# A change to a kernel

A Trainium2 kernel in raw Bass. Each change is traced through the code before it is run; then its result is given, and at the end why.

## The inputs

From the reference program:

~~~python
kernel_name = 'mk_metaformer_d2_conv_nhwc256_r4_bad007'
~~~

The reference program's inputs, by name, type and shape:

~~~text
x: float32 [32, 16, 16, 64]
L0_conv_W_in: float32 [64, 168]
L0_conv_dt_bias: float32 [8]
L0_conv_A_log: float32 [8]
L0_conv_D_param: float32 [8]
L0_conv_ln_gamma: float32 [128]
L0_conv_ln_beta: float32 [128]
L0_conv_W_out: float32 [128, 64]
L0_ffn_gate_w: float32 [64, 8]
L0_ffn_gate_b: float32 [8]
L0_ffn_W1: float32 [8, 64, 128]
L0_ffn_b1: float32 [8, 128]
L0_ffn_W2: float32 [8, 128, 64]
L0_ffn_b2: float32 [8, 64]
L1_conv_gamma_k: float32 [1, 1, 8, 64]
L1_conv_gamma_s: float32 [3, 3, 64, 1]
L1_conv_beta: float32 [64]
L1_conv_beta_outside: float32 [64]
L1_conv_gamma_outside: float32 [64]
L1_ffn_Wg: float32 [64, 8]
L1_ffn_bg: float32 [8]
L1_ffn_W1: float32 [8, 64, 256]
L1_ffn_b1: float32 [8, 256]
L1_ffn_W2: float32 [8, 256, 64]
L1_ffn_b2: float32 [8, 64]
~~~

## The kernel

This version passes the check below. Parts that the changes do not touch are left out, as marked.

~~~python
from contextlib import ExitStack
import numpy as np
import concourse.bass as bass
from concourse import mybir
F32 = mybir.dt.float32
F16 = mybir.dt.float16
ACT = mybir.ActivationFunctionType
ALU = mybir.AluOpType
AX = mybir.AxisListType.X
P = 128
IMAGES, SIDE, C = 32, 16, 64
PIX = SIDE * SIDE
IPG = 4
GROUPS = IMAGES // IPG
TOK = IPG * PIX
T = TOK // P
HALF = TOK // 2
E = 8
PAIRS = E // 2
INNER, STATE, HEADS = 128, 16, 8
HDIM = INNER // HEADS
PROJ = INNER + 2 * STATE + HEADS
# ... lines 23 to 25 left out
WS = 16.0
class Count:
    def __init__(self, sem, per):
        self.sem, self.per = sem, per
    def at(self, g, k=None):
        return g * self.per + (self.per if k is None else k)
SLOTS = E * sum(CHUNKS)
# ... lines 33 to 63 stand in the diff
    return moe_start(0, g) - AB_LEAD
def cd_start(g):
    return moe_start(0, g) + E * CHUNKS[0] + LAG + 2
def final_slots(layer, g, at):
    m = moe_start(layer, g)
    return m + at["final"][2 * layer], m + at["final"][2 * layer + 1]
def walk(moe, final, ab, cd, at, store=None):
    for slot in range(ab_start(0), moe_start(1, GROUPS - 1) + 2 * SLOTS):
# ... lines 72 to 76 left out
        for g in range(GROUPS):
# ... lines 78 to 80 left out
                        final((layer, g), half)
            if store and slot == moe_start(1, g) + STORE_AT:
                store(g)
            for stage, start, table in ((ab, ab_start(g), at["ab"]), (cd, cd_start(g), at["cd"])):
                for step, s in table.items():
# ... lines 86 to 92 stand in the diff
    ORDER = sorted(((l, g) for l in range(2) for g in range(GROUPS)), key=lambda m: moe_start(*m))
    POS = {m: n for n, m in enumerate(ORDER)}
    CHUNK_BASE = {}
    n = 0
    for m in ORDER:
        CHUNK_BASE[m] = n
        n += E * CHUNKS[m[0]]
    with ExitStack() as ctx:
        def sb(name, shape, dt=F32):
            return ctx.enter_context(nc.sbuf_tensor(name, shape, dt))
# ... lines 103 to 106 left out
        def count(name, per):
            return Count(sem(name), per)
        ident16 = sb("ident16", [P, P], F16)
        ident32 = sb("ident32", [P, P])
        fold = sb("fold", [P, C])
        neg_half = sb("neg_half", [P, T])
        iota_m8 = sb("iota_m8", [P, E])
        win_f = sb("win_f", [P, PROJ])
        win = sb("win", [P, 2, PROJ], F16)
# ... lines 116 to 122 stand in the diff
        ones = sb("ones", [P, P])
        out_bias = sb("out_bias", [P, C])
        dtb = sb("dtb", [P, HEADS])
        alog = sb("alog", [P, HEADS])
        expa = sb("expa", [P, HEADS])
        dpar = sb("dpar", [P, HEADS])
        gw_f = [sb(f"gw_f{l}", [P, E]) for l in range(2)]
        gw = [sb(f"gw{l}", [P, 2, E], F16) for l in range(2)]
        gb = [sb(f"gb{l}", [P, E]) for l in range(2)]
        NC = [E * c for c in CHUNKS]
        w1 = [sb(f"w1_{l}", [P, 2, NC[l], P], F16) for l in range(2)]
# ... lines 134 to 142 left out
        X0b = sb("X0b", [P, T, C])
        X1 = [sb(f"X1_{i}", [P, T, C]) for i in range(2)]
# ... lines 145 to 157 left out
        xsplit_b = sb("xsplit_b", [P, T, 2 * C], F16)
        xsplit = sb("xsplit", [P, T, 2 * C], F16)
        xsplit2 = sb("xsplit2", [P, T, 2 * C], F16)
        stat = {L: sb(f"stat_{L}", [P, 4, T]) for L in "anbcd"}
        xTa = sb("xTa", [P, TOK], F16)
        xT = [[sb(f"xT{l}_{i}", [P, TOK], F16) for i in range(2)] for l in range(2)]
        proj = sb("proj", [P, T, PROJ])
# ... lines 165 to 176 stand in the diff
        wTs = [sb(f"wTs{l}", [E * T, P]) for l in range(2)]
        WB = [sb(f"WB{l}", [P, PAIRS, TOK]) for l in range(2)]
        H = sb("H", [P, RING, TOK])
        w1_f = H[:, 0:2, :].rearrange("p n h -> p (n h)")
        w1_f1 = H[:, 2:4, :].rearrange("p n h -> p (n h)")
        ACC = [sb(f"ACC{l}", [P, TOK]) for l in range(2)]
        YW = sb("YW", [P, 4, HALF])
        PAD = sb("PAD", [P, 2 * SIDE + 3, SIDE + 2])
        nacc = sb("nacc", [P, 2 * SIDE + 2, SIDE])
        xg = sb("xg", [P, 2, PIX])
        zT = sb("zT", [P, 2, PIX])
        scratch = [[nc.dram_tensor(f"w_scratch{l}_{i}", [E, TOK], F32).ap() for i in range(2)] for l in range(2)]
        hP = [psum(f"hP{i}", [P, TOK]) for i in range(2)]
        yP = [psum(f"yP{i}", [P, HALF]) for i in range(2)]
        sA = psum("sA", [P, HALF])
        sC = psum("sC", [P, HALF])
        sA16 = sA[:, :].bitcast(F16)
        sC16 = sC[:, :].bitcast(F16)
        loaded = {which: sem(f"loaded_{which}") for which in LOADS}
        w1_loaded = sem("w1_loaded")
        mix_loaded = sem("mix_loaded")
        zeroed = sem("zeroed")
        ident_made = sem("ident_made")
        prep = sem("prep")
# ... lines 201 to 225 stand in the diff
        gv = [count(f"gv{l}", GV) for l in range(2)]
        ge = [count(f"ge{l}", 1) for l in range(2)]
        wtr = [count(f"wtr{l}", 1) for l in range(2)]
        wts = [count(f"wts{l}", 1) for l in range(2)]
        w_out = [[sem(f"w_out{l}_{i}") for i in range(2)] for l in range(2)]
        w_in = [[sem(f"w_in{l}_{i}") for i in range(2)] for l in range(2)]
        x2b = count("x2b", 1)
        ctr = count("ctr", 1)
        sqT = count("sqT", 4)
        cmm = count("cmm", 1)
        tap = count("tap", 9)
        nact = count("nact", 2)
# ... lines 238 to 255 left out
        def y_unit(m, s):
            n = s - LAG
            if not 0 <= n < E * CHUNKS[m[0]]:
                return None
            j, r = divmod(n, 2 * CHUNKS[m[0]])
# ... lines 261 to 267 stand in the diff
            uses = sorted(uses, key=lambda u: u[0])
            return {u[1:]: b[1:] for b, u in zip(uses, uses[1:])}
        BEFORE_A = previous((ab_start(g) + PE_AT["ab"][k], k, g) for g in range(GROUPS) for k in A_USES)
        BEFORE_C = previous([(cd_start(g) + PE_AT["cd"][at], k, g) for g in range(GROUPS) for k, at in C_USES.items()]
                            + [(final_slots(l, g, PE_AT)[h] - 0.5, ("fin", l, h), g) for g in range(GROUPS) for l in range(2)
                               for h in range(2)])
        def a_read(name, g):
            if (name, g) not in BEFORE_A:
# ... lines 276 to 283 stand in the diff
            if (name, g) not in BEFORE_C:
                return zeroed, 1
            name, g = BEFORE_C[(name, g)]
            if name[0] == "fin":
                return fin, 2 * POS[(name[1], g)] + name[2] + 1
            count, k = {"turn_c": (sqT, 4), "pool": (tap, 2), "turn_u": (cz, 2), "turn_d": (trS["d"], 1),
                        "gate": (gv[1], 1), "send": (wts[1], 1)}[name]
            return count.sem, count.at(g, k)
# ... lines 292 to 299 left out
        def per_tile(ap, width):
            return ap.unsqueeze(2).to_broadcast([P, T, width])
        def per_col(ap, n, width):
            return ap.unsqueeze(1).to_broadcast([P, n, width])
        LN = {
            "a": dict(x=X0, c=xcen, q=xsq, n=xnrm, s=xsplit, w=C, eps=1e-6),
# ... lines 306 to 316 stand in the diff
        block = ctx.enter_context(nc.Block())
        @block.sync
        def _(sp):
            def rep(ap):
                return ap.partition_broadcast(P)
            def both_halves(dst, src):
                return [(dst[half * C:half * C + C], src) for half in range(2)]
            def load(which, pairs):
                assert len(pairs) == LOADS[which]
                for dst, src in pairs:
                    sp.dma_start(dst, src).then_inc(loaded[which], 16)
# ... lines 328 to 364 left out
            def ab(g, k):
                if k == "decay" and g + 1 < GROUPS:
                    if g >= 1:
                        sp.wait_ge(x0b.sem, x0b.at(g - 1))
                        sp.wait_ge(ln_v["a"].sem, ln_v["a"].at(g - 1, 2))
# ... lines 370 to 383 left out
        def _(pool):
# ... lines 385 to 391 left out
            pool.tensor_tensor(fold[:, :], ident32[:, 0:C], ident32[:, C:2 * C], ALU.add).then_inc(ident_made, 1)
            def variance(L, g):
                d, st = LN[L], stat[L]
                pool.wait_ge(ln_v[L].sem, ln_v[L].at(g, 3))
                if L == "a" and g == 0:
                    pool.wait_ge(zeroed, 5)
                pool.tensor_scalar(st[:, 2, :], st[:, 1, :], 1.0 / d["w"], d["eps"], ALU.mult, ALU.add)\
                    .then_inc(ln_p[L].sem, 1)
                pool.wait_ge(ln_p[L].sem, ln_p[L].at(g, 1))
                pool.tensor_tensor(st[:, 3, :], st[:, 2, :], neg_half[:, :], ALU.pow).then_inc(ln_p[L].sem, 1)
            def lo_part(L, g):
                hi, lo = parts(L)
                pool.wait_ge(ln_v[L].sem, ln_v[L].at(g, 5))
                pool.tensor_tensor(lo, LN[L]["n"][:, :, :], hi, ALU.subtract).then_inc(ln_lo[L].sem, 1)
            def ab(g, k):
                if k == "sums_a":
# ... lines 408 to 423 stand in the diff
                    if g >= 1:
                        pool.wait_ge(x1v.sem, x1v.at(g - 1))
# ... lines 426 to 435 stand in the diff
                if k == "sums_c":
                    variance("c", g)
                elif k == "norm_c":
                    if g >= 1:
                        pool.wait_ge(cz.sem, cz.at(g - 1))
                    pool.wait_ge(fin, 2 * (POS[(0, g)] + 1))
                    if g == 0:
                        pool.wait_ge(loaded["conv1"], 16 * LOADS["conv1"])
                    pool.tensor_tensor(X2b[:, :, :], X2[g % 2][:, :, :], per_col(bo_rep[:, :], T, C), ALU.add)\
                        .then_inc(x2b.sem, 1)
                elif k == "scale":
# ... lines 447 to 452 left out
            def moe(m, s):
                unit = y_unit(m, s - 2)
                l = m[0]
                if unit and unit[0] >= 1 and unit[2] == CHUNKS[l] - 1:
                    j, hf, _ = unit
                    u = 8 * POS[m] + 2 * j + hf
                    cols = slice(hf * HALF, (hf + 1) * HALF)
# ... lines 460 to 462 left out
                    pool.tensor_tensor(ACC[l][:, cols], ACC[l][:, cols], YW[:, u % 4, :], ALU.add).then_inc(summed, 1)
# ... lines 464 to 470 left out
        def _(act):
            act.wait_ge(loaded["in"], 16 * LOADS["in"])
# ... lines 473 to 478 left out
            def squares(L, g):
                d = LN[L]
                act.wait_ge(ln_v[L].sem, ln_v[L].at(g, 2))
                nc.scalar.activation(d["q"][:, :, :], d["c"][:, :, :], ACT.Square).then_inc(ln_s[L].sem, 1)
            def evacuate_T(L, g, src, dst, k=None):
                act.wait_ge(tr[L].sem, tr[L].at(g, k))
                nc.scalar.activation(dst, src, ACT.Copy).then_inc(trS[L].sem, 1)
            def gate_exp(l, g):
                act.wait_ge(gv[l].sem, gv[l].at(g, 3))
                exp_ln_tables()
                nc.scalar.activation(gt[l][:, 2], gt[l][:, 1], ACT.Exp).then_inc(ge[l].sem, 1)
            def gate_evac(l, g, src):
# ... lines 491 to 493 left out
                nc.scalar.activation(wTs[l][:, :], src[0:E * T, 0:P], ACT.Copy).then_inc(wts[l].sem, 1)
            def ab(g, k):
                if k == "sums_a":
                    squares("a", g)
                elif k == "turn_a":
                    evacuate_T("a", g, sA16, xTa[:, :])
                elif k in ("proj0", "proj1", "proj2"):
                    n = int(k[-1])
                    tiles = slice(3 * n, min(3 * n + 3, T))
                    cols = (tiles.stop - tiles.start) * PROJ
                    act.wait_ge(pj.sem, pj.at(g, n + 1))
                    nc.scalar.activation(proj[:, tiles, :].rearrange("p t n -> p (t n)"), sA[:, 0:cols], ACT.Copy,
# ... lines 506 to 526 stand in the diff
                    if g >= 2:
                        act.wait_ge(h_ready, CHUNK_BASE[(0, g - 2)] + E)
                    evacuate_T("b", g, sA16, xT[0][g % 2][:, :])
                elif k == "top2":
                    gate_exp(0, g)
                elif k == "send":
                    gate_evac(0, g, sA)
            def cd(g, k):
                if k == "sums_c":
                    squares("c", g)
                elif k == "turn_c":
                    act.wait_ge(ctr.sem, ctr.at(g))
                    if g == 0:
                        act.wait_ge(zeroed, 2)
                        act.wait_ge(loaded["conv1"], 16 * LOADS["conv1"])
                    for q in range(2):
                        nc.scalar.activation(
                            pixels[:, q].rearrange("p r (c k) -> p k r c", k=2),
                            sC[:, q * 256:(q + 1) * 256].rearrange("p (k r c) -> p k r c", k=2, c=SIDE // 2),
                            ACT.Square).then_inc(sqT.sem, 1)
                    for q in range(2):
                        nc.scalar.activation(
                            xg[:, q].rearrange("p (n k) -> p k n", k=2),
                            sC[:, q * 256:(q + 1) * 256].rearrange("p (k n) -> p k n", k=2),
                            ACT.Copy, scale=go_col[:, 0:1]).then_inc(sqT.sem, 1)
                elif k == "norms":
                    act.wait_ge(tap.sem, tap.at(g))
                    exp_ln_tables()
                    nc.scalar.activation(norms, norms, ACT.Ln, bias=nbias[:, 0:1]).then_inc(nact.sem, 1)
                    act.wait_ge(nact.sem, nact.at(g, 1))
                    nc.scalar.activation(norms, norms, ACT.Exp, scale=-0.5).then_inc(nact.sem, 1)
# ... lines 558 to 569 left out
            def moe(m, s):
                l, g = m
                ch = CHUNKS[l]
                if s < E * ch:
# ... lines 574 to 576 left out
                    if n == 0:
                        act.wait_ge(prep, PREP["experts1"])
                        act.wait_ge(loaded["experts0"], 16 * LOADS["experts0"])
# ... lines 580 to 586 left out
                    nc.scalar.activation(H[:, s % RING, :], hP[s % 2][:, :], ACT.Gelu,
                                         bias=b1[l][:, e * ch + c:e * ch + c + 1], scale=1.0 / WS)\
# ... lines 589 to 591 left out
        def _(pe):
            pe.wait_ge(ident_made, 5)
            def transposes16(L, g, dst, src, after, k=None):
                for sm, v in after:
                    pe.wait_ge(sm, v)
                for t in range(T):
                    mm = nc.tensor.transpose(dst[:, t * P:(t + 1) * P], src(t), ident16[:, :])
                mm.then_inc(tr[L].sem, 1)
            def gate_product(l, g, ps, src):
                if g == 0:
                    pe.wait_ge(prep, PREP[f"experts{l}"])
                pe.wait_ge(trS[("b", "d")[l]].sem, trS[("b", "d")[l]].at(g))
                for t in range(T):
                    for s in range(2):
                        mm = nc.tensor.matmul(ps[:, t * E:(t + 1) * E], src[:, t * P:(t + 1) * P], gw[l][:, s, :],
                                              start=(s == 0), stop=(s == 1))
                mm.then_inc(gmm[l].sem, 1)
            def gate_transpose(l, g, ps):
                pe.wait_ge(gv[l].sem, gv[l].at(g))
                nc.tensor.transpose(ps[0:E * T, 0:P], wgt[l][:, :, :], ident32[:, :]).then_inc(wtr[l].sem, 1)
            def ab(g, k):
                if k == "turn_a":
                    after = [a_read(k, g)]
                    transposes16("a", g, sA16, lambda t: xsplit[:, t, :],
                                 after + [(ln_lo["a"].sem, ln_lo["a"].at(g))])
                elif k in ("proj0", "proj1", "proj2"):
                    n = int(k[-1])
                    pe.wait_ge(*a_read(k, g))
                    if k == "proj0" and g == 0:
                        pe.wait_ge(prep, PREP["in"])
                    pe.wait_ge(trS["a"].sem, trS["a"].at(g))
                    for t in range(3 * n, min(3 * n + 3, T)):
                        for s in range(2):
                            mm = nc.tensor.matmul(sA[:, (t - 3 * n) * PROJ:(t - 3 * n + 1) * PROJ],
                                                  xTa[:, t * P:(t + 1) * P], win[:, s, :],
                                                  start=(s == 0), stop=(s == 1))
                    mm.then_inc(pj.sem, 1)
                elif k == "c_cols":
                    pe.wait_ge(*a_read(k, g))
                    for s in range(2):
                        for hf in range(2):
                            mm = nc.tensor.matmul(sA[32 * hf:32 * hf + 32, :], win_c[:, s, :],
                                                  xTa[:, hf * HALF:(hf + 1) * HALF], start=(s == 0), stop=(s == 1))
                    mm.then_inc(ct.sem, 1)
                    if g == 0:
                        pe.wait_ge(prep, PREP["out"])
                        nc.tensor.matmul(sC[:, 0:C], bet_rep[:, :], wout_f[:, :], start=True, stop=True)\
                            .then_inc(bias_mm, 1)
                elif k == "state":
                    pe.wait_ge(*a_read(k, g))
                    pe.wait_ge(ctC.sem, ctC.at(g))
                    pe.wait_ge(dtv.sem, dtv.at(g))
                    for m in range(IPG):
                        b = 32 * (m // 2)
                        for t in range(2):
                            mm = nc.tensor.matmul(sA[b:b + 32, (m % 2) * INNER:(m % 2 + 1) * INNER],
                                                  proj[:, 2 * m + t, INNER:INNER + 2 * STATE], Vs[:, 2 * m + t, :],
                                                  start=(t == 0), stop=(t == 1))
                    mm.then_inc(kv.sem, 1)
# ... lines 651 to 674 stand in the diff
                                 [a_read(k, g), (ln_lo["b"].sem, ln_lo["b"].at(g))])
                elif k == "gate":
                    pe.wait_ge(*a_read(k, g))
                    gate_product(0, g, sA, xT[0][g % 2])
                elif k == "send":
                    pe.wait_ge(*a_read(k, g))
                    gate_transpose(0, g, sA)
            def cd(g, k):
                if k == "turn_c":
# ... lines 684 to 686 left out
                    pe.wait_ge(ln_v["c"].sem, ln_v["c"].at(g))
                    for n in range(4):
                        mm = nc.tensor.transpose(sC[:, n * P:(n + 1) * P], xnrm2[:, 2 * n:2 * n + 2, :], ident32[:, :])
                    mm.then_inc(ctr.sem, 1)
# ... lines 691 to 695 left out
                elif k == "turn_u":
                    pe.wait_ge(*c_read("turn_u", g))
                    pe.wait_ge(nsc.sem, nsc.at(g))
                    for q in range(2):
                        for kk in range(2):
                            src = zT[:, q, kk::2]
                            n = 2 * q + kk
                            mm = nc.tensor.transpose(sC[:, n * P:(n + 1) * P], src, ident32[:, :])
                    mm.then_inc(utr.sem, 1)
                elif k == "turn_d":
                    transposes16("d", g, sC16, lambda t: xsplit2[:, t, :],
                                 [c_read("turn_d", g), (ln_lo["d"].sem, ln_lo["d"].at(g))])
                elif k == "gate":
                    pe.wait_ge(*c_read("gate", g))
                    gate_product(1, g, sC, xT[1][g % 2])
                elif k == "send":
                    pe.wait_ge(*c_read("send", g))
                    gate_transpose(1, g, sC)
            def moe(m, s):
                l, g = m
                ch = CHUNKS[l]
                if s < E * ch:
                    n = CHUNK_BASE[m] + s
                    if s == 0:
                        pe.wait_ge(trS["bd"[l]].sem, trS["bd"[l]].at(g))
# ... lines 721 to 725 left out
                    for sp in range(2):
                        for hf in range(2):
                            for b in range(2):
                                mm = nc.tensor.matmul(hP[s % 2][b * C:(b + 1) * C, hf * HALF:(hf + 1) * HALF],
# ... lines 730 to 734 left out
                if unit:
                    j, hf, c = unit
                    u = 8 * POS[m] + 2 * j + hf
                    if g == 0 and j == 0 and hf == 0 and c == 0:
                        pe.wait_ge(loaded[f"experts{l}"], 16 * LOADS[f"experts{l}"])
# ... lines 740 to 742 left out
                    for a in range(2):
                        mm = nc.tensor.matmul(yP[hf][a * C:(a + 1) * C, :], w2[l][:, (2 * j + a) * ch + c, :],
                                              H[:, (2 * ch * j + 2 * c + a) % RING, hf * HALF:(hf + 1) * HALF],
                                              start=(c == 0), stop=(c == ch - 1))
                    if c == ch - 1:
                        mm.then_inc(y_ready, 1)
            def final(m, half):
# ... lines 750 to 752 left out
                for t in range(4):
                    col = (4 * half + t) * P
                    mm = nc.tensor.matmul(sC[:, t * C:(t + 1) * C], ACC[l][:, col:col + P], fold[:, :],
                                          start=True, stop=True)
                mm.then_inc(ftr, 1)
            walk(moe, final, ab, cd, PE_AT)
        @block.vector
        def _(dve):
            v = nc.vector
            steps = [0]
            def did(ins):
                ins.then_inc(prep, 1)
                steps[0] += 1
# ... lines 766 to 768 left out
            v.memset(ones[:, :], 1.0).then_inc(zeroed, 1)
            v.memset(neg_half[:, :], -0.5).then_inc(zeroed, 1)
# ... lines 771 to 774 left out
            def split(dst_hi, dst_lo, src):
                did(v.tensor_scalar(dst_hi, src, WS, None, ALU.mult))
                dve.wait_ge(prep, steps[0])
                did(v.scalar_tensor_tensor(out=dst_lo, in0=src, scalar=WS, in1=dst_hi, op0=ALU.mult,
                                           op1=ALU.subtract))
            flat = [w1[l][:, :, :, :].rearrange("p s n h -> p s (n h)") for l in range(2)]
            def prepare(which):
                if which == "in":
                    dve.wait_ge(loaded["in"], 16 * LOADS["in"])
                    split(win[:, 0, :], win[:, 1, :], win_f[:, :])
                    dve.wait_ge(prep, steps[0])
                    did(v.tensor_copy(win_c[:, :, 0:STATE], win[:, :, INNER + STATE:INNER + 2 * STATE]))
                elif which == "out":
# ... lines 788 to 795 stand in the diff
                elif which == "experts0":
                    dve.wait_ge(loaded["experts0"], 16 * LOADS["experts0"])
                    split(gw[0][:, 0, :], gw[0][:, 1, :], gw_f[0][:, :])
                    split(flat[0][:, 0], flat[0][:, 1], w1_f[:, 0:NC[0] * P])
                elif which == "experts1":
                    dve.wait_ge(loaded["experts1"], 16 * LOADS["experts1"])
                    split(gw[1][:, 0, :], gw[1][:, 1, :], gw_f[1][:, :])
                    dve.wait_ge(w1_loaded, 32)
                    split(flat[1][:, 0], flat[1][:, 1], w1_f1[:, :])
                    dve.wait_ge(loaded["conv1"], 16 * LOADS["conv1"])
                    did(v.tensor_scalar(nbias[:, :], nbias[:, :], 1e-6, None, ALU.add))
                assert steps[0] == PREP[which]
            def centre(L, g, waits):
                d, st = LN[L], stat[L]
                xin = d["x"][g % 2]
                for sm, val in waits:
                    dve.wait_ge(sm, val)
                v.tensor_reduce(st[:, 0, :], xin[:, :, :], AX, ALU.add).then_inc(ln_v[L].sem, 1)
                dve.wait_ge(ln_v[L].sem, ln_v[L].at(g, 1))
                v.scalar_tensor_tensor(out=d["c"][:, :, :], in0=per_tile(st[:, 0, :], d["w"]), scalar=-1.0 / d["w"],
                                       in1=xin[:, :, :], op0=ALU.mult, op1=ALU.add).then_inc(ln_v[L].sem, 1)
            def square_sum(L, g):
                dve.wait_ge(ln_s[L].sem, ln_s[L].at(g))
                v.tensor_reduce(stat[L][:, 1, :], LN[L]["q"][:, :, :], AX, ALU.add).then_inc(ln_v[L].sem, 1)
            def normalise(L, g, waits):
                d = LN[L]
                dve.wait_ge(ln_p[L].sem, ln_p[L].at(g))
                for sm, val in waits:
                    dve.wait_ge(sm, val)
                if L == "c":
                    for q in range(2):
                        t4 = slice(4 * q, 4 * q + 4)
                        v.tensor_tensor(xnrm2[:, t4, :].rearrange("p (k m) c -> p m k c", k=2),
                                        xcen2[:, t4, :].rearrange("p (m k) c -> p m k c", k=2),
                                        stat[L][:, 3, t4].rearrange("p (m k) -> p m k", k=2).unsqueeze(3)
                                        .to_broadcast([P, 2, 2, C]), ALU.mult).then_inc(ln_v[L].sem, 1)
                    return
                v.tensor_tensor(d["n"][:, :, :], d["c"][:, :, :], per_tile(stat[L][:, 3, :], d["w"]), ALU.mult)\
                    .then_inc(ln_v[L].sem, 1)
                dve.wait_ge(ln_v[L].sem, ln_v[L].at(g, 4))
                v.tensor_copy(parts(L)[0], d["n"][:, :, :]).then_inc(ln_v[L].sem, 1)
                if L in "bd":
                    hi, lo = parts(L)
                    dve.wait_ge(ln_v[L].sem, ln_v[L].at(g, 5))
                    v.tensor_tensor(lo, d["n"][:, :, :], hi, ALU.subtract).then_inc(ln_lo[L].sem, 1)
            def top2(l, g, ps):
                G, S, c = gt[l], gs[l], gv[l]
                def after(k):
# ... lines 844 to 872 left out
                v.tensor_tensor(G[:, 8], iota, per_tile(S[:, 3], E), ALU.is_equal).then_inc(c.sem, 1)
                after(12)
                v.tensor_tensor(G[:, 9], G[:, 4], G[:, 8], ALU.add).then_inc(c.sem, 1)
            def gate_weights(l, g):
                G, S, c = gt[l], gs[l], gv[l]
                def after(k):
# ... lines 879 to 881 left out
                v.tensor_tensor(G[:, 10], G[:, 2], G[:, 9], ALU.mult).then_inc(c.sem, 1)
                after(14)
                v.tensor_reduce(S[:, 4], G[:, 2] if l == 0 else G[:, 10], AX, ALU.add).then_inc(c.sem, 1)
# ... lines 885 to 889 left out
            def ab(g, k):
                if k == "centre_a":
                    waits = [(x_loaded[g % 2], 16 * (g // 2 + 1))]
                    if g >= 1:
                        waits.append((trS["a"].sem, trS["a"].at(g - 1)))
                    centre("a", g, waits)
# ... lines 896 to 901 left out
                elif k == "decay":
                    dve.wait_ge(pjS.sem, pjS.at(g))
                    if g == 0:
                        prepare("out")
                    if g >= 1:
                        dve.wait_ge(kv.sem, kv.at(g - 1))
# ... lines 908 to 912 left out
                elif k == "values":
                    if g == 0:
                        prepare("bias")
                        dve.wait_ge(prep_act, 1)
                    dve.wait_ge(dts.sem, dts.at(g))
                    v.scalar_tensor_tensor(out=zdt[:, 4], in0=zdt[:, 0], scalar=0.0, in1=zdt[:, 3], op0=ALU.max,
                                           op1=ALU.add).then_inc(dtv.sem, 1)
                    dve.wait_ge(dtv.sem, dtv.at(g, 3))
                    v.scalar_tensor_tensor(out=zdt[:, 1], in0=zdt[:, 4], scalar=-1.0, in1=per_col(expa[:, :], T, HEADS),
                                           op0=ALU.mult, op1=ALU.mult).then_inc(dtv.sem, 1)
                    dve.wait_ge(dtv.sem, dtv.at(g, 4))
                    v.tensor_tensor(Vs[:, :, :].rearrange("p t (h d) -> p t h d", h=HEADS),
# ... lines 925 to 955 stand in the diff
                    if g >= 1:
                        waits.append((trS["b"].sem, trS["b"].at(g - 1)))
                    centre("b", g, waits)
                elif k == "sums_b":
                    square_sum("b", g)
                elif k == "norm_b":
                    normalise("b", g, [])
                elif k == "top2":
                    if g == 0:
                        prepare("experts1")
                    top2(0, g, sA)
                elif k == "weights":
                    gate_weights(0, g)
            def cd(g, k):
                if k == "centre_c":
                    waits = [(fin, 2 * (POS[(0, g)] + 1))]
                    if g >= 1:
                        waits.append((trS["d"].sem, trS["d"].at(g - 1)))
                    centre("c", g, waits)
# ... lines 975 to 978 left out
                elif k in ("pool0", "pool1", "pool2", "pool3"):
                    part = int(k[-1])
                    neighbours = [(i, j) for i in range(3) for j in range(3) if (i, j) != (1, 1)]
                    rows = 2 * SIDE + 1
                    if k == "pool0":
                        dve.wait_ge(cmm.sem, cmm.at(g))
                        for q in range(2):
                            v.scalar_tensor_tensor(
                                out=norms[:, q], in0=PAD[:, q * (SIDE + 1):q * (SIDE + 1) + SIDE, 0:SIDE],
                                scalar=taps[:, 0:1], in1=sC[:, q * PIX:(q + 1) * PIX].rearrange("p (r c) -> p r c", r=SIDE),
                                op0=ALU.mult, op1=ALU.add).then_inc(tap.sem, 1)
                    for n in range(max(1, 2 * part), 2 * part + 2):
                        i, j = neighbours[n]
                        dve.wait_ge(tap.sem, tap.at(g, n + 1))
                        v.scalar_tensor_tensor(out=nacc[:, 0:rows, :], in0=PAD[:, i:i + rows, j:j + SIDE],
                                               scalar=taps[:, 3 * i + j:3 * i + j + 1], in1=nacc[:, 0:rows, :],
                                               op0=ALU.mult, op1=ALU.add).then_inc(tap.sem, 1)
# ... lines 996 to 1006 left out
                elif k == "centre_d":
                    centre("d", g, [(cz.sem, cz.at(g))])
# ... lines 1009 to 1016 left out
            def moe(m, s):
                unit = y_unit(m, s - 1)
                l, g = m
                if unit and unit[2] == CHUNKS[l] - 1:
                    j, hf, _ = unit
                    u = 8 * POS[m] + 2 * j + hf
                    cols = slice(hf * HALF, (hf + 1) * HALF)
# ... lines 1024 to 1052 left out
def kernel(**inputs):
# ... lines 1054 to 1057 left out
    for name in _INS:
        a = np.ascontiguousarray(inputs[name])
        arrays[f"in_{name}"] = a
        args.append(nc.dram_tensor(f"in_{name}", a.shape, mybir.dt.from_np(a.dtype), kind="ExternalInput").ap())
    shape = (IMAGES, SIDE, SIDE, C)
    args.append(nc.dram_tensor("out_0", shape, F32, kind="ExternalOutput").ap())
# ... lines 1064 to 1066 left out
~~~

## The check

Each version is built for the chip and then run in the instruction-level simulator with its race detector on. The run must end, and the outputs must be finite and agree with the reference within bounds. A version can fail by a data race, a semaphore race, a deadlock, NaN or inf, wrong values, a read of memory that it has not written, or a refusal by the build. The simulator fills memory that was never written with NaN and refuses most reads of bytes that still belong to an earlier tile. The race detector takes semaphore waits and drains, with what follows from them, as order. Queue order serves between TensorE's matmuls and transposes, except in the row-tile case below; on another engine it does not order a compute instruction's write after an earlier compute instruction's read, whatever the distance. It also counts as data races, when nothing orders them, two engines on one PSUM bank and 32-partition quadrant, reads included; two matmuls from different row tiles of one tiling mode into one bank and quadrant; and two Pool instructions in which different Q7 cores both read or both write the same 16 partitions, the cores being counted from each operand's start partition. A wait on an engine's compute instruction covers its earlier compute instructions. Most reads of SBUF or PSUM bytes last written under another tensor's name are refused, padding included.

## Change 1, to the kernel above

~~~diff
--- before.py
+++ after.py
@@ -33,31 +33,31 @@
 LAG = 4
 NO_FINAL = (-1, -1, -1, -1)
 PE_AT = dict(
-    ab=dict(turn_a=12, proj0=17, proj1=19, proj2=20, c_cols=21, state=23, y0=24, y1=26, turn_hi=32,
-            turn_lo=34, mix_out=35, turn_b=38, gate=41, send=43),
+    ab=dict(turn_a=12, proj0=17, proj1=19, proj2=20, c_cols=21, state=23, y0=24, y1=26, y_sums=28,
+            mix_out=29, turn_b=32, gate=35, send=37),
     cd=dict(turn_c=4, pool0=4, turn_u=11, turn_d=15, gate=16, send=19),
     final=(12, 14, 24, 26))
 ACT_AT = dict(
-    ab=dict(sums_a=7, turn_a=12, proj0=17, proj1=18, proj2=19, c_cols=21, decay=21, state=23, sums_n=28,
-            turn_hi=32, turn_lo=33, sums_b=36, turn_b=37, top2=41, send=42),
+    ab=dict(sums_a=5, turn_a=12, proj0=17, proj1=18, proj2=19, c_cols=21, decay=21, y0=24, y1=26,
+            sums_b=30, turn_b=31, top2=35, send=36),
     cd=dict(sums_c=1, turn_c=4, norms=9, sums_d=11, turn_d=14, top2=17, send=18),
     final=NO_FINAL)
 DVE_AT = dict(
-    ab=dict(centre_a=0, sums_a=6, norm_a=10, decay=21, values=22, y0=25, y1=27, centre_n=28, sums_n=29,
-            norm_n=30, mix_out=35, centre_b=35, sums_b=36, norm_b=37, top2=41, weights=41),
+    ab=dict(centre_a=0, sums_a=7, norm_a=10, decay=21, values=22, state=23, y_sums=28, mix_out=29,
+            centre_b=29, sums_b=30, norm_b=31, top2=35, weights=35),
     cd=dict(centre_c=1, sums_c=1, norm_c=3, pool0=5, pool1=6, pool2=7, pool3=7, turn_u=10, centre_d=10,
             sums_d=12, norm_d=14, top2=17, weights=18),
     final=(12, 13, 24, 27))
 POOL_AT = dict(
-    ab=dict(sums_a=7, norm_a=9, decay=25, state=26, sums_n=30, norm_n=31, sums_b=34),
+    ab=dict(sums_a=7, norm_a=9, state=26, y_sums=28, sums_b=29),
     cd=dict(sums_c=1, norm_c=2, scale=8, sums_d=12),
     final=NO_FINAL)
 SP_AT = dict(
-    ab=dict(decay=22, send=41),
+    ab=dict(decay=22, send=35),
     cd=dict(send=21),
     final=NO_FINAL)
 STORE_AT = 36
-AB_LEAD = 42
+AB_LEAD = 36
 def moe_start(layer, g):
     return SLOTS * (g - 1) if layer == 0 else SLOTS * g + E
 def ab_start(g):
@@ -86,7 +86,7 @@
                     if slot == start + s:
                         stage(g, step)
 LOADS = {"in": 4, "out": 4, "experts0": 9, "conv1": 7, "experts1": 7}
-PREP = {"in": 3, "out": 7, "bias": 8, "experts0": 12, "experts1": 17}
+PREP = {"in": 3, "out": 10, "bias": 11, "experts0": 15, "experts1": 20}
 def build_metaformer(nc, x, W_in, dt_bias, A_log, D_param, ln_gamma, ln_beta, W_out, g0_w, g0_b, m0_W1, m0_b1,
                      m0_W2, m0_b2, gamma_k, gamma_s, beta, beta_out, gamma_out, g1_w, g1_b, m1_W1, m1_b1, m1_W2,
                      m1_b2, out):
@@ -116,7 +116,9 @@
         win_c = sb("win_c", [P, 2, 32], F16)
         wout_f = sb("wout_f", [P, C])
         wout_g = sb("wout_g", [P, C])
-        wout = sb("wout", [P, 2, C], F16)
+        wd_f = sb("wd_f", [P, INNER])
+        wd_mean = sb("wd_mean", [P, 1])
+        wd = sb("wd", [P, 2, INNER], F16)
         gam_col = sb("gam_col", [P, 1])
         bet_col = sb("bet_col", [P, 1])
         bet_rep = sb("bet_rep", [P, P])
@@ -165,12 +167,10 @@
         ctS = sb("ctS", [64, HALF])
         zdt = sb("zdt", [P, 5, T, HEADS])
         Vs = sb("Vs", [P, T, INNER])
-        Yd = sb("Yd", [P, T, INNER])
-        Yc = sb("Yc", [P, T, INNER])
-        Ysq = Vs
+        kv_mean = sb("kv_mean", [64, 2])
         KVs = sb("KVs", [64, 2 * INNER])
-        ysplit = sb("ysplit", [P, 2, T, INNER], F16)
-        yT = sb("yT", [P, 2, TOK], F16)
+        yT = sb("yT", [P, TOK])
+        ysq = sb("ysq", [P, TOK])
         gt = [sb(f"gt{l}", [P, 12, T, E]) for l in range(2)]
         gs = [sb(f"gs{l}", [P, 6, T]) for l in range(2)]
         wgt = [sb(f"wgt{l}", [P, E, T]) for l in range(2)]
@@ -201,25 +201,28 @@
         prep_act = sem("prep_act")
         bias_mm = sem("bias_mm")
         x_loaded = [sem(f"x_loaded{i}") for i in range(2)]
-        ln_v = {L: count(f"ln_v_{L}", 5) for L in "anbcd"}
-        ln_s = {L: count(f"ln_s_{L}", 1) for L in "anbcd"}
-        ln_p = {L: count(f"ln_p_{L}", 2) for L in "anbcd"}
-        ln_lo = {L: count(f"ln_lo_{L}", 1) for L in "anbd"}
-        tr = {L: count(f"tr_{L}", 2 if L == "n" else 1) for L in "anbd"}
-        trS = {L: count(f"trS_{L}", 2 if L == "n" else 1) for L in "anbd"}
+        ln_v = {L: count(f"ln_v_{L}", 5) for L in "abcd"}
+        ln_s = {L: count(f"ln_s_{L}", 1) for L in "abcd"}
+        ln_p = {L: count(f"ln_p_{L}", 2) for L in "abcd"}
+        ln_lo = {L: count(f"ln_lo_{L}", 1) for L in "abd"}
+        tr = {L: count(f"tr_{L}", 1) for L in "abd"}
+        trS = {L: count(f"trS_{L}", 1) for L in "abd"}
         pj = count("pj", 3)
         pjS = count("pjS", 3)
         ct = count("ct", 1)
         ctC = count("ctC", 1)
         dtv = count("dtv", 5)
         dts = count("dts", 2)
-        vd = count("vd", 1)
         x0b = count("x0b", 1)
         kv = count("kv", 1)
-        kvS = count("kvS", 1)
+        kvC = count("kvC", 2)
         ymm = count("ymm", 2)
-        yv = count("yv", 2)
+        yev = count("yev", 4)
+        ysm = count("ysm", 1)
+        yvar = count("yvar", 1)
+        yrs = count("yrs", 1)
         omm = count("omm", 1)
+        x1s = count("x1s", 1)
         x1v = count("x1v", 1)
         gmm = [count(f"gmm{l}", 1) for l in range(2)]
         GV = 17
@@ -261,7 +264,7 @@
             return (j, *divmod(r, CHUNKS[m[0]]))
         def sums_until(u):
             return 6 * (u // 8) + max(0, u % 8 - 1)
-        A_USES = ("turn_a", "proj0", "proj1", "proj2", "c_cols", "state", "y0", "y1", "turn_hi", "turn_lo", "mix_out",
+        A_USES = ("turn_a", "proj0", "proj1", "proj2", "c_cols", "state", "y0", "y1", "y_sums", "mix_out",
                   "turn_b", "gate", "send")
         C_USES = dict(turn_c="turn_c", pool="pool0", turn_u="turn_u", turn_d="turn_d", gate="gate", send="send")
         def previous(uses):
@@ -276,8 +279,8 @@
                 return zeroed, 1
             name, g = BEFORE_A[(name, g)]
             count, k = {"turn_a": (trS["a"], 1), "proj0": (pjS, 1), "proj1": (pjS, 2), "proj2": (pjS, 3),
-                        "c_cols": (ctC, 1), "state": (kvS, 1), "y0": (yv, 1), "y1": (yv, 2), "turn_hi": (trS["n"], 1),
-                        "turn_lo": (trS["n"], 2), "mix_out": (x1v, 1), "turn_b": (trS["b"], 1), "gate": (gv[0], 1),
+                        "c_cols": (ctC, 1), "state": (kvC, 2), "y0": (yev, 2), "y1": (yev, 4), "y_sums": (yvar, 1),
+                        "mix_out": (x1s, 1), "turn_b": (trS["b"], 1), "gate": (gv[0], 1),
                         "send": (wts[0], 1)}[name]
             return count.sem, count.at(g, k)
         def c_read(name, g):
@@ -306,11 +309,8 @@
             "b": dict(x=X1, c=xcen_b, q=xsq_b, n=xnrm_b, s=xsplit_b, w=C, eps=1e-5),
             "c": dict(x=X2, c=xcen2, q=xsq2, n=xnrm2, s=None, w=C, eps=1e-6),
             "d": dict(x=X3, c=xcen2, q=xsq2, n=xnrm2, s=xsplit2, w=C, eps=1e-5),
-            "n": dict(x=(Yd, Yd), c=Yc, q=Ysq, n=Yc, s=None, w=INNER, eps=1e-5),
         }
         def parts(L):
-            if L == "n":
-                return ysplit[:, 0], ysplit[:, 1]
             s = LN[L]["s"]
             return s[:, :, 0:C], s[:, :, C:2 * C]
         ctx.enter_context(nc.allow_non_contiguous_dma(reason="a few small constants are laid out per channel"))
@@ -408,16 +408,6 @@
                     variance("a", g)
                 elif k == "norm_a":
                     lo_part("a", g)
-                elif k == "decay":
-                    pool.wait_ge(pjS.sem, pjS.at(g))
-                    if g == 0:
-                        pool.wait_ge(loaded["out"], 16 * LOADS["out"])
-                    else:
-                        pool.wait_ge(ln_v["n"].sem, ln_v["n"].at(g - 1, 2))
-                    pool.tensor_tensor(Yd[:, :, :].rearrange("p t (h d) -> p t h d", h=HEADS),
-                                       proj[:, :, 0:INNER].rearrange("p t (h d) -> p t h d", h=HEADS),
-                                       dpar[:, :].unsqueeze(1).unsqueeze(3).to_broadcast([P, T, HEADS, HDIM]),
-                                       ALU.mult).then_inc(vd.sem, 1)
                 elif k == "state":
                     if g == 0:
                         pool.wait_ge(prep, PREP["bias"])
@@ -426,10 +416,10 @@
                     pool.wait_ge(x_loaded[g % 2], 16 * (g // 2 + 1))
                     pool.tensor_tensor(X0b[:, :, :], X0[g % 2][:, :, :], per_col(out_bias[:, :], T, C), ALU.add)\
                         .then_inc(x0b.sem, 1)
-                elif k == "sums_n":
-                    variance("n", g)
-                elif k == "norm_n":
-                    lo_part("n", g)
+                elif k == "y_sums":
+                    pool.wait_ge(yvar.sem, yvar.at(g))
+                    pool.tensor_tensor(stat["n"][:, 3, :], stat["n"][:, 2, :], neg_half[:, :], ALU.pow)\
+                        .then_inc(yrs.sem, 1)
                 elif k == "sums_b":
                     variance("b", g)
             def cd(g, k):
@@ -506,21 +496,19 @@
                                          scale=1.0 / WS).then_inc(pjS.sem, 1)
                 elif k == "c_cols":
                     act.wait_ge(ct.sem, ct.at(g))
-                    nc.scalar.activation(ctS[:, :], sA[0:64, :], ACT.Copy, scale=1.0 / WS).then_inc(ctC.sem, 1)
+                    nc.scalar.activation(ctS[:, :], sA[0:64, :], ACT.Copy).then_inc(ctC.sem, 1)
                 elif k == "decay":
                     act.wait_ge(dtv.sem, dtv.at(g, 2))
                     exp_ln_tables()
                     nc.scalar.activation(zdt[:, 2], zdt[:, 1], ACT.Exp).then_inc(dts.sem, 1)
                     act.wait_ge(dts.sem, dts.at(g, 1))
                     nc.scalar.activation(zdt[:, 3], zdt[:, 2], ACT.Ln, bias=1.0).then_inc(dts.sem, 1)
-                elif k == "state":
-                    act.wait_ge(kv.sem, kv.at(g))
-                    nc.scalar.activation(KVs[:, :], sA[0:64, 0:2 * INNER], ACT.Copy).then_inc(kvS.sem, 1)
-                elif k == "sums_n":
-                    squares("n", g)
-                elif k in ("turn_hi", "turn_lo"):
-                    hl = int(k == "turn_lo")
-                    evacuate_T("n", g, sA16, yT[:, hl, :], hl + 1)
+                elif k in ("y0", "y1"):
+                    hf = int(k[-1])
+                    cols = slice(hf * HALF, (hf + 1) * HALF)
+                    act.wait_ge(ymm.sem, ymm.at(g, hf + 1))
+                    nc.scalar.activation(ysq[:, cols], sA[:, :], ACT.Square, scale=1.0 / WS).then_inc(yev.sem, 1)
+                    nc.scalar.activation(yT[:, cols], sA[:, :], ACT.Copy, scale=1.0 / WS).then_inc(yev.sem, 1)
                 elif k == "sums_b":
                     squares("b", g)
                 elif k == "turn_b":
@@ -651,24 +639,28 @@
                 elif k in ("y0", "y1"):
                     hf = int(k[-1])
                     pe.wait_ge(*a_read(k, g))
-                    pe.wait_ge(kvS.sem, kvS.at(g))
+                    pe.wait_ge(kvC.sem, kvC.at(g))
                     q = slice(32 * hf, 32 * hf + STATE)
-                    for t in range(4):
-                        mm = nc.tensor.matmul(sA[:, t * INNER:(t + 1) * INNER], ctS[q, t * P:(t + 1) * P],
-                                              KVs[q, (t // 2) * INNER:(t // 2 + 1) * INNER], start=True, stop=True)
+                    for t in range(2):
+                        for s in range(2):
+                            nc.tensor.matmul(sA[:, t * PIX:(t + 1) * PIX], wd[:, s, :],
+                                             xTa[:, hf * HALF + t * PIX:hf * HALF + (t + 1) * PIX],
+                                             start=(s == 0), stop=False)
+                        mm = nc.tensor.matmul(sA[:, t * PIX:(t + 1) * PIX], KVs[q, t * INNER:(t + 1) * INNER],
+                                              ctS[q, t * PIX:(t + 1) * PIX], start=False, stop=True)
                     mm.then_inc(ymm.sem, 1)
-                elif k in ("turn_hi", "turn_lo"):
-                    hl = int(k == "turn_lo")
-                    part = ln_lo["n"].at(g) if hl else ln_v["n"].at(g, 5)
-                    after = [a_read(k, g), ((ln_lo if hl else ln_v)["n"].sem, part)]
-                    transposes16("n", g, sA16, lambda t: ysplit[:, hl, t, :], after)
+                elif k == "y_sums":
+                    pe.wait_ge(*a_read(k, g))
+                    pe.wait_ge(yev.sem, yev.at(g))
+                    for t in range(T):
+                        mm = nc.tensor.matmul(sA[:, t:t + 1], ysq[:, t * P:(t + 1) * P], ones[:, 0:1],
+                                              start=True, stop=True)
+                    mm.then_inc(ysm.sem, 1)
                 elif k == "mix_out":
                     pe.wait_ge(*a_read(k, g))
-                    pe.wait_ge(trS["n"].sem, trS["n"].at(g))
                     for t in range(T):
-                        for n in range(4):
-                            mm = nc.tensor.matmul(sA[:, t * C:(t + 1) * C], yT[:, n // 2, t * P:(t + 1) * P],
-                                                  wout[:, n % 2, :], start=(n == 0), stop=(n == 3))
+                        mm = nc.tensor.matmul(sA[:, t * C:(t + 1) * C], yT[:, t * P:(t + 1) * P], wout_g[:, :],
+                                              start=True, stop=True)
                     mm.then_inc(omm.sem, 1)
                 elif k == "turn_b":
                     transposes16("b", g, sA16, lambda t: xsplit_b[:, t, :],
@@ -788,8 +780,16 @@
                     dve.wait_ge(loaded["out"], 16 * LOADS["out"])
                     did(v.tensor_scalar(wout_g[:, :], wout_f[:, :], gam_col[:, 0:1], None, ALU.mult))
                     did(v.tensor_scalar(bet_rep[:, :], ones[:, :], bet_col[:, 0:1], None, ALU.mult))
+                    did(v.tensor_tensor(wd_f[:, :].rearrange("p (h d) -> p h d", h=HEADS),
+                                        win_f[:, 0:INNER].rearrange("p (h d) -> p h d", h=HEADS),
+                                        dpar[:, :].unsqueeze(2).to_broadcast([P, HEADS, HDIM]), ALU.mult))
                     dve.wait_ge(prep, steps[0])
-                    split(wout[:, 0, :], wout[:, 1, :], wout_g[:, :])
+                    did(v.tensor_reduce(wd_mean[:, :], wd_f[:, :], AX, ALU.add))
+                    dve.wait_ge(prep, steps[0])
+                    did(v.scalar_tensor_tensor(out=wd_f[:, :], in0=wd_mean[:, :].to_broadcast([P, INNER]),
+                                               scalar=-1.0 / INNER, in1=wd_f[:, :], op0=ALU.mult, op1=ALU.add))
+                    dve.wait_ge(prep, steps[0])
+                    split(wd[:, 0, :], wd[:, 1, :], wd_f[:, :])
                 elif which == "bias":
                     dve.wait_ge(bias_mm, 1)
                     did(v.tensor_copy(out_bias[:, :], sC[:, 0:C]))
@@ -925,31 +925,31 @@
                                     proj[:, :, 0:INNER].rearrange("p t (h d) -> p t h d", h=HEADS),
                                     zdt[:, 1].unsqueeze(3).to_broadcast([P, T, HEADS, HDIM]), ALU.mult)\
                         .then_inc(dtv.sem, 1)
-                elif k in ("y0", "y1"):
-                    hf = int(k[-1])
-                    dve.wait_ge(vd.sem, vd.at(g))
-                    dve.wait_ge(ymm.sem, ymm.at(g, hf + 1))
-                    ys = Yd[:, 4 * hf:4 * hf + 4, :]
-                    v.tensor_tensor(ys, sA[:, :].rearrange("p (t n) -> p t n", t=4), ys, ALU.add).then_inc(yv.sem, 1)
-                elif k == "centre_n":
-                    waits = [(yv.sem, yv.at(g))]
-                    if g >= 1:
-                        waits.append((ln_lo["n"].sem, ln_lo["n"].at(g - 1)))
-                    centre("n", g, waits)
-                elif k == "sums_n":
-                    square_sum("n", g)
+                elif k == "state":
+                    state = sA[0:64, 0:2 * INNER].rearrange("p (m n) -> p m n", m=2)
+                    dve.wait_ge(kv.sem, kv.at(g))
+                    v.tensor_reduce(kv_mean[:, :], state, AX, ALU.add).then_inc(kvC.sem, 1)
+                    dve.wait_ge(kvC.sem, kvC.at(g, 1))
+                    v.scalar_tensor_tensor(out=KVs[:, :].rearrange("p (m n) -> p m n", m=2),
+                                           in0=kv_mean[:, :].unsqueeze(2).to_broadcast([64, 2, INNER]),
+                                           scalar=-1.0 / INNER, in1=state, op0=ALU.mult, op1=ALU.add)\
+                        .then_inc(kvC.sem, 1)
+                elif k == "y_sums":
+                    dve.wait_ge(ysm.sem, ysm.at(g))
+                    v.tensor_scalar(stat["n"][:, 2, :], sA[:, 0:T], 1.0 / INNER, 1e-5, ALU.mult, ALU.add)\
+                        .then_inc(yvar.sem, 1)
                     if g == 0:
                         prepare("experts0")
-                elif k == "norm_n":
-                    waits = [(trS["n"].sem, trS["n"].at(g - 1))] if g >= 1 else []
-                    normalise("n", g, waits)
                 elif k == "mix_out":
                     dve.wait_ge(omm.sem, omm.at(g))
                     dve.wait_ge(x0b.sem, x0b.at(g))
                     if g >= 2:
                         dve.wait_ge(fin, 2 * (POS[(0, g - 2)] + 1))
-                    v.scalar_tensor_tensor(out=X1[g % 2][:, :, :], in0=sA[:, :].rearrange("p (t c) -> p t c", t=T),
-                                           scalar=1.0 / WS, in1=X0b[:, :, :], op0=ALU.mult, op1=ALU.add)\
+                    dve.wait_ge(yrs.sem, yrs.at(g))
+                    v.tensor_tensor(X1[g % 2][:, :, :], sA[:, :].rearrange("p (t c) -> p t c", t=T),
+                                    per_tile(stat["n"][:, 3, :], C), ALU.mult).then_inc(x1s.sem, 1)
+                    dve.wait_ge(x1s.sem, x1s.at(g))
+                    v.tensor_tensor(X1[g % 2][:, :, :], X1[g % 2][:, :, :], X0b[:, :, :], ALU.add)\
                         .then_inc(x1v.sem, 1)
                 elif k == "centre_b":
                     waits = [(x1v.sem, x1v.at(g))]
~~~

### Trace

1. The hunks, in order.
 - Schedule tables: `turn_hi`, `turn_lo` and the `n` steps go; `y_sums` enters PE, DVE and Pool; the tail of `ab` moves about six slots earlier (PE `turn_b=32, gate=35, send=37`; ACT `turn_b=31, top2=35, send=36`; SP `send=35`); `AB_LEAD` goes from 42 to 36.
 - `PREP` grows by 3 from "out" onward.
 - Buffers: `wout`, `Yd`, `Yc`, `ysplit` out; `wd_f`, `wd_mean`, `wd`, `kv_mean`, `ysq` in; `yT` becomes fp32.
 - Semaphores: `vd`, `kvS`, `yv` out; `kvC` (2), `yev` (4), `ysm`, `yvar`, `yrs`, `x1s` in.
 - `A_USES` and the `a_read` table follow; `LN["n"]` and its `parts` go.
 - Pool: `decay` product removed, `y_sums` power added.
 - ACT: `ctS` unscaled; `y0`/`y1` write `ysq`, `yT` from sA.
 - PE: `y0`/`y1` three-matmul groups, `y_sums`, fp32 `mix_out`.
 - DVE: `wd` preparation, `state` centring into `KVs`, `y_sums`, two-step `mix_out`.

2. PREP count. "out" had `wout_g`, `bet_rep` and a two-instruction split: 3+4=7. Now there are `wout_g`, `bet_rep`, `wd_f`, `wd_mean`, the centring, and two of split: 3+7=10. The later values 11, 15, 20 each rise by 3. The assert holds.

3. Scale and algebra. Is sA in `y0` in one scale? `wd` is WS times the centred D·W product; `ctS` keeps its factor WS and `KVs` has none. Both terms carry WS, and ACT removes it with `scale=1.0 / WS`. Mean over INNER is removed from both, so `ysq` summed over 128 partitions, divided by INNER plus 1e-5, is the variance. Applying the inverse root after the projection is linear per token. The values agree.

4. PSUM groups in `y0`. For t=0: start, no start, then the KVs term with `start=False`; then t=1 starts. The Trainium skill's PSUM page says a start clears the written bits of the whole bank in the touched quadrants, not the data. Columns 0:256 are complete by then, so nothing is lost. The K=16 matmuls of one half share one row tile; the K=128 ones belong to another tiling mode. Between y0 and y1 stands `yev` at 2.

5. New reads. `kv_mean` [64,2] is written by the reduce and awaited through `kvC.at(g, 1)`. `ysq` is awaited by `yev.at(g)`. `stat["n"]` still exists, as its loop runs over "anbcd"; DVE writes row 2, Pool reads it after `yvar`, DVE reads row 3 after `yrs`. Each DVE instruction has at most one PSUM tensor input. `neg_half` is covered through Pool's earlier wait on `zeroed`.

6. The schedule period. Line 23 to 25 hide CHUNKS, but the printed code fixes it. `split(flat[1][:, 0], ..., w1_f1[:, :])` moves 2·TOK = 2048 columns, so NC[1]·128 = 2048, NC[1]=16, CHUNKS[1]=2. For layer 0, the last y unit is at slot 8·ch+3 and `final` half 1 is at 14 on PE: ch=2 would give 19, after the final that needs it, so CHUNKS[0]=1. SLOTS = 8·3 = 24. `moe_start(1, g) = SLOTS*g + E` agrees with eight slots for layer 0.

7. Overlap of adjacent groups. `ab_start(g+1) = ab_start(g) + 24`, while `ab` reaches step 37. Steps 24 to 37 of group g therefore share slots with steps 0 to 13 of group g+1. In group g's offsets, PE has `gate(g)` at 35, `turn_a(g+1)` at 24+12 = 36, `send(g)` at 37, `proj0(g+1)` at 41. All four use sA.

8. What does `send(g)` wait for on PE? `BEFORE_A` sorts by slot, so the use before `send(0)` (37) is `turn_a(1)` (36). The table gives `"turn_a": (trS["a"], 1)`, hence `pe.wait_ge(*a_read(k, g))` waits for `trS_a >= 1*1 + 1 = 2`. That second increment comes only from ACT's `evacuate_T("a", 1, ...)`.

9. In which order does ACT meet these? ACT `send(0)` is at offset 36 and ACT `turn_a(1)` at 24+12 = 36: one slot. Inside a slot `walk` runs `for g in range(GROUPS)`, with the stage loop inside, so ACT is given `send(0)` first and `turn_a(1)` after it. ACT `send(0)` calls `gate_evac(0, 0, sA)`, which copies `src[0:E * T, 0:P]`, the output of `gate_transpose`. Its leading lines 491 to 493 are left out; `wtr`, which `gate_transpose` increments, is the semaphore made for this copy, and without that order the copy would race.

10. The cycle, followed with numbers. PE `turn_a(1)` waits `gv0.at(0,1)=1` and `ln_lo_a=2`; both arrive, and `tr_a` becomes 2. PE `send(0)` then waits `trS_a>=2`. ACT stands at `send(0)`, needing `wtr0>=1`, which PE posts only after that wait. ACT's `trS_a` increment to 2 lies behind it. The skill's PSUM page says the ScalarE queue is strict FIFO, so `turn_a(1)` cannot pass. Neither engine moves.

11. Does the same arithmetic hang the earlier tables, which would refute the model? There PE had gate(g) 41, proj0(g+1) 41, send(g) 43, proj1(g+1) 43, and ACT top2(g) 41, proj0(g+1) 41, send(g) 42, proj1(g+1) 42. `send(0)` follows `proj0(1)` on both engines and precedes `proj1(1)` on both. The orders match, so no cycle arises. The model stands, and the fresh conflict comes from PE 36/37 against ACT 36/36.

12. Remaining places. ACT `turn_b` 31 against PE 32 keeps the previous one-slot gap, with no use of the next group between. `ctS` and `yT` reuse is covered through PE's later signals, since a wait covers earlier instructions of the engine. Pool's `sums_b` at 29 waits for DVE at 30, which needs `centre_b` and ACT, neither behind Pool's later work.

13. Weighing. The arithmetic and new buffers hold up. The cross order of `send(0)` and `turn_a(1)` on PE and ACT is met in the first group on every schedule; its one unseen link is the `wtr` wait, without which a race would stand instead. The forecast is a deadlock.

Verdict before the run: it deadlocks (chance of passing: 4 in 100).

### Result

The version deadlocked.

~~~text
DeadlockException: Deadlock detected!
simulate(): machine quiescent with 19 timeline(s) still parked — deadlock:
  core 0 I-105: parked on SemWait { wait: SyncWait { sync_type: semaphore, id: 160, ant_name: Some("wts0"), wait_mode: sem_ge_imm, wait_value: Some(1), wait_reg: None }, receive_overhead_ns: 0 }
  core 0 I-1891: parked on SemWait { wait: SyncWait { sync_type: semaphore, id: 132, ant_name: Some("trS_a"), wait_mode: sem_ge_imm, wait_value: Some(2), wait_reg: None }, receive_overhead_ns: 12 }
  core 0 I-254: parked on SemWait { wait: SyncWait { sync_type: semaphore, id: 182, ant_name: Some("scaled"), wait_mode: sem_ge_imm, wait_value: Some(3), wait_reg: None }, receive_overhead_ns: 35 }
  core 0 I-5818: parked on SemWait { wait: SyncWait { sync_type: semaphore, id: 181, ant_name: Some("y_ready"), wait_mode: sem_ge_imm, wait_value: Some(1), wait_reg: None }, receive_overhead_ns: 11 }
  core 0 I-768: parked on SemWait { wait: SyncWait { sync_type: semaphore, id: 158, ant_name: Some("wtr0"), wait_mode: sem_ge_imm, wait_value: Some(1), wait_reg: None }, receive_overhead_ns: 8 }
[cut]
~~~

## Trying a fix

Steps 8 to 10 found this fault: `trS_a` at 2 is the tensor queue's wait before `send(0)`, and `wtr0` at 1 the scalar queue's in `send(0)`. `ACT_AT` must put `send` after the next group's `turn_a`, as `PE_AT` does; `wts0` then follows.

~~~diff
--- before.py
+++ after.py
@@ -40,5 +40,5 @@
 ACT_AT = dict(
     ab=dict(sums_a=5, turn_a=12, proj0=17, proj1=18, proj2=19, c_cols=21, decay=21, y0=24, y1=26,
-            sums_b=30, turn_b=31, top2=35, send=36),
+            sums_b=30, turn_b=31, top2=35, send=37),
     cd=dict(sums_c=1, turn_c=4, norms=9, sums_d=11, turn_d=14, top2=17, send=18),
     final=NO_FINAL)
~~~

At 37 the scalar queue issues `turn_a(1)`, slot 36, before `send(0)`, matching the tensor queue, so `trS_a` reaches 2 and `wtr0` can follow. The weights are first multiplied near slot 41, so the later copy still precedes them. In slot 37 `sums_d` of an older group comes first, but its chain needs only `turn_u`, which precedes `send` on the tensor queue. The risk is a race or wrong value that the deadlock hid, in the new mixer or in unseen lines. Chance of passing: 84 in 100.

The patched version passed the check.

The pass confirms that issuing ACT `send`(0) behind `turn_a`(1) removes the deadlock, with no race or wrong value behind it; the patched version was not run on a chip. It cures the fault and adds no wait. It gives up one slot: the gate copy is issued behind the next group's transpose copy. PE `send=36` is another place. The forecast's slot 41 and its `turn_u` chain rest partly on left-out lines.

## Why change 1 failed

The rule is general: the semaphore waits and the queue orders of in-order engines, two or more, must not form a cycle. Before the change both engines issued `turn_a` of the next group ahead of `send`, which protected these lines. A chip would hang too: the Trainium skill's PSUM page calls the ScalarE queue strict FIFO, and its hang page lists unsatisfiable waits as a cause.

The trace in hindsight. The forecast was right. Steps 8 to 10 decided it, and they hold. Step 9 rested on left-out lines for ACT's wait; the message settles that. Step 11 also holds: in the passing kernel `turn_a`(1) at 36 preceded `send`(0) on both engines (43 on PE, 42 on ACT). The patched version restores that order by one ACT slot and passes, which bears out the slot model, the 24-slot period of step 6 and, for this check, the arithmetic and buffers that step 13 accepted.

To carry over. When step tables of a software-pipelined kernel are shortened, list every engine's order of steps across adjacent groups on a shared bank, ties included, and check that no derived wait needs a step that stands, on another in-order engine, behind a step that needs work queued after that wait.
